# A change to a kernel

A Trainium2 kernel in raw Bass. Each change is traced through the code before it is run; then its result is given, and at the end why.

## The inputs

From the reference program:

~~~python
kernel_name = 'mk_metaformer_d1_conv_nchw256_225dac'
_drawn_inputs = setup_inputs
def setup_inputs(seed: int = 0):
    np.random.seed(seed)
    _w = jnp.asarray
    def _rec_inputs():
        import jax
        import jax.numpy as jnp
        _gk = jax.random.key(seed)
        x = -0.000125 + 0.9999 * jax.random.normal(jax.random.fold_in(_gk, 1), (32, 256, 64, 64), jnp.float32)
        return x
    x = _rec_inputs()
    def _L0_conv_setup():
        import jax, jax.numpy as jnp
        import numpy as np
        K = 2
        LAMBDA_ALPHA = 1.0
        LAMBDA_BETA = 0.5
        key = jax.random.key(seed)
        k1, k2, k3, k4, k5 = jax.random.split(key, 5)
        bs, C, H, W = (32, 256, 64, 64)
        R = 8
        hid = C // R
        x = jax.random.normal(k1, (bs, C, H, W), dtype=jnp.float32)
        w1 = jax.random.normal(k2, (hid, C), dtype=jnp.float32) * 0.05
        b1 = jnp.zeros((hid,), dtype=jnp.float32)
        w2 = jax.random.normal(k3, (K, 2 * C, hid), dtype=jnp.float32) * 0.05
        b2 = jax.random.normal(k4, (K, 2 * C), dtype=jnp.float32) * 0.05
        return {'x': x, 'w1': w1, 'b1': b1, 'w2': w2, 'b2': b2}
    _L0_conv_all = _L0_conv_setup()
    _L0_conv_in = {k: v for k, v in _L0_conv_all.items() if k in ('w1', 'b1', 'w2', 'b2', )}
    del _L0_conv_all
    def _L0_ffn_setup():
        import jax, jax.numpy as jnp
        import numpy as np
        B, S, D = (8, 4096, 256)
        H = 4 * D
        CAPACITY = 0.5
        key = jax.random.key(seed)
        ks = jax.random.split(key, 6)
        x = jax.random.normal(ks[0], (B, S, D), dtype=jnp.float32)
        attention_mask = jnp.zeros((B, 1, 1, S), dtype=jnp.float32)
        wr = jax.random.normal(ks[1], (D, 1), dtype=jnp.float32) * 0.02
        br = jnp.zeros((1,), dtype=jnp.float32)
        w1 = jax.random.normal(ks[2], (D, H), dtype=jnp.float32) * 0.02
        b1 = jnp.zeros((H,), dtype=jnp.float32)
        w2 = jax.random.normal(ks[3], (H, D), dtype=jnp.float32) * 0.02
        b2 = jnp.zeros((D,), dtype=jnp.float32)
        return {'x': x, 'attention_mask': attention_mask, 'wr': wr, 'br': br, 'w1': w1, 'b1': b1, 'w2': w2, 'b2': b2}
    _L0_ffn_all = _L0_ffn_setup()
    _L0_ffn_in = {k: v for k, v in _L0_ffn_all.items() if k in ('attention_mask', 'wr', 'br', 'w1', 'b1', 'w2', 'b2', )}
    del _L0_ffn_all
    return {
        "x": x,
        "L0_conv_w1": _L0_conv_in["w1"],
        "L0_conv_b1": _L0_conv_in["b1"],
        "L0_conv_w2": _L0_conv_in["w2"],
        "L0_conv_b2": _L0_conv_in["b2"],
        "L0_ffn_attention_mask": _L0_ffn_in["attention_mask"],
        "L0_ffn_wr": _L0_ffn_in["wr"],
        "L0_ffn_br": _L0_ffn_in["br"],
        "L0_ffn_w1": _L0_ffn_in["w1"],
        "L0_ffn_b1": _L0_ffn_in["b1"],
        "L0_ffn_w2": _L0_ffn_in["w2"],
        "L0_ffn_b2": _L0_ffn_in["b2"],
    }
def setup_inputs(seed=0):
    import zlib
    import numpy as np
    out = dict(_drawn_inputs(seed))
    spreads = {'L0_conv_b1': (0.0, 0.8), 'L0_ffn_b1': (0.0, 0.8), 'L0_ffn_b2': (0.0, 0.8)}
    factors = {'L0_conv_w1': 8.0,
     'L0_conv_w2': 8.0,
     'L0_conv_b2': 4.316,
     'L0_ffn_wr': 5.84,
     'L0_ffn_w1': 6.815,
     'L0_ffn_w2': 6.354}
    for name, (base, spread) in spreads.items():
        noise = np.random.default_rng([zlib.crc32(name.encode()), seed]).standard_normal(out[name].shape)
        drawn = base * np.exp(spread * noise) if base else spread * noise
        out[name] = jnp.asarray(drawn.astype(out[name].dtype))
    for name, factor in factors.items():
        out[name] = (out[name] * factor).astype(out[name].dtype)
    return out
~~~

## The kernel

This version passes the check below. Parts that the changes do not touch are left out, as marked.

~~~python
from contextlib import ExitStack
from concourse import mybir
from concourse.bass import IndirectOffsetOnAxis
ALU = mybir.AluOpType
ACT = mybir.ActivationFunctionType
F32 = mybir.dt.float32
F32R = mybir.dt.float32r
BF16 = mybir.dt.bfloat16
I32 = mybir.dt.int32
U32 = mybir.dt.uint32
# ... lines 11 to 25 stand in the diff
    slots = {e: [[] for _ in range(2 * steps)] for e in ("SP", "POOL", "PE", "ACT", "DVE")}
    def put(stage, k, **at):
        for engine, step in at.items():
            periods, slot = divmod(int(round(2 * step)), 2 * steps)
            slots[engine][slot].append((stage, -periods, k))
# ... lines 31 to 40 stand in the diff
        put("CV", k, PE=t, ACT=t, DVE=t + 0.5)
    for k in range(chunks):
        t = AT["N2"] + AT["CVd"] * k
# ... lines 44 to 47 left out
    for r in range(8):
        t = AT["TK"] + AT["TKd"] * r
        put("TK", r, DVE=t, PE=t + 0.5)
    put("RANK1", 0, DVE=AT["RANK"], PE=AT["RANK"] + 0.5)
    for i in range(2):
# ... lines 53 to 59 stand in the diff
        put("LT", k, SP=AT["LT"] + AT["LTd"] * k)
        put("N1", k, DVE=AT["N1"] + AT["N1d"] * k)
    for i in range(2):
# ... lines 63 to 72 left out
    put("SE4", 0, DVE=t + 2.5)
    return slots
def bank_uses(plan_, steps, offsets):
# ... lines 76 to 84 stand in the diff
                      ffn_w2, ffn_b2, consts, out):
    IMAGES, C, TOKENS = x.shape
    H = ffn_w1.shape[1]
    HALVES = C // P
    BLOCKS = TOKENS // P
    CHUNK = 512
    CHUNKS = TOKENS // CHUNK
    SLOTS = TOKENS // 2
    CHOSEN = SLOTS - 1
    FCHUNKS = SLOTS // CHUNK
    HB = H // P
    STEPS = FCHUNKS * HB
    KGROUPS = 4
    DIGITS = 15
    ROUNDS = 8
    ROWS = IMAGES * TOKENS
    OFFSET, SCALE, WEIGHT, ROW_ID = C, C + 1, C + 2, C + 3
    ROW = C + EXTRA
# ... lines 103 to 109 left out
    with ctx:
        def sb(name, shape, dt):
            return ctx.enter_context(nc.sbuf_tensor(name, shape, dt))
        def sem(name):
            return ctx.enter_context(nc.semaphore(name))
        X = sb("X", [P, HALVES, X_RING * CHUNK], F32)
# ... lines 116 to 138 stand in the diff
        cb1 = sb("cb1", [P, 1], F32)
        cw2 = sb("cw2", [P, C], F32)
        cb2 = sb("cb2", [P, HALVES, KGROUPS], F32)
        rw = sb("rw", [P, HALVES], F32)
        rb = sb("rb", [P, 1], F32)
        rw_sum = sb("rw_sum", [P, 1], F32)
        rw_c = sb("rw_c", [P, HALVES, 32], F32)
# ... lines 146 to 151 stand in the diff
        offset1 = sb("offset1", [P, BLOCKS], F32)
        mean = [sb(f"mean{n}", [P, BLOCKS], F32) for n in range(2)]
        rstd = [sb(f"rstd{n}", [P, BLOCKS], F32) for n in range(2)]
        z_scale = sb("z_scale", [P, BLOCKS], F32)
        z_offset = sb("z_offset", [P, BLOCKS], F32)
# ... lines 157 to 160 left out
        group_mask = sb("group_mask", [P, KGROUPS], F32)
# ... lines 162 to 176 left out
        incl = [sb(f"incl{i}", [P, BLOCKS], F32) for i in range(2)]
        before = [sb(f"before{i}", [P, BLOCKS], F32) for i in range(2)]
        need = sb("need", [P, 1], F32)
        chosen = incl[0]
        ones_row = sb("ones_row", [P, BLOCKS], F32)
        psum = [ctx.enter_context(nc.psum_tensor(f"psum{i}", [P, 512], F32)) for i in range(8)]
        y_ps, h_ps, aux_ps = psum[0:2], psum[2:4], psum[4:4 + AUX]
        gate_ps = psum[7]
        POOL_COL, SE_COL, LOGIT_COL, LINE_COL = 0, 16, 64, 256
        x_table = [nc.dram_tensor(f"x_table{q}", (SLOTS, ROW), F32).ap() for q in range(TURN)]
        s_const = sem("s_const")
        s_met = sem("s_met")
        s_wload = sem("s_wload")
# ... lines 190 to 215 left out
        s_x2 = sem("s_x2")
        s_logit = sem("s_logit")
        s_line = sem("s_line")
# ... lines 219 to 240 stand in the diff
        FIRST_FULL, N_FULL = 1, IMAGES - AHEAD - 1
        class Period:
            def __init__(self, b, q, offsets, before, used):
# ... lines 244 to 248 left out
            def image(self, off):
                return self.b + off, (self.q + off) % TURN
            def jobs(self, engine, slot):
                return [job for job in PLAN[engine][slot] if job[1] in self.offsets]
# ... lines 253 to 258 left out
            def bank(self, job, h=0):
                return aux_ps[(self.used + self.index(job + (h,))) % AUX]
# ... lines 261 to 285 left out
        def settled(eng):
            eng.sem_inc(s_met, 1)
        def later(b, least):
# ... lines 289 to 318 stand in the diff
                sp.dma_start(x_table[q][SLOTS - 1:SLOTS, C:ROW], spare[0:1, :]).then_inc(s_zrow, DMA)
            sp.wait_ge(s_zrow, 2 * TURN * DMA)
            def period(p):
                for slot in range(2 * STEPS):
                    for kind, off, k in p.jobs("SP", slot):
                        b, q = p.image(off)
                        if kind == "LT":
                            if later(b, TURN):
                                if k == 0:
                                    sp.wait_ge(s_scat, DMA * BLOCKS * (b - TURN + 1))
                                    settled(sp)
                                sp.wait_ge(s_dense[k], DMA * (b - TURN + 1))
                                settled(sp)
                            elif b == 1 and k == 0:
                                sp.wait_ge(s_wsplit, 2)
                                settled(sp)
                            load_tokens(b, q, k)
                        elif kind == "LX":
                            if later(b, 1) or k >= X_RING:
                                sp.wait_ge(s_logit, CHUNKS * b + k - X_RING + 1)
                                settled(sp)
# ... lines 340 to 346 stand in the diff
                        elif kind == "RL":
# ... lines 348 to 363 stand in the diff
            def stage(p, job):
                kind, off, k = job
                b, q = p.image(off)
                if kind == "SC":
# ... lines 368 to 374 stand in the diff
                            x_table[q], IndirectOffsetOnAxis(ap=index[:, j:j + 1], axis=0), T[q][:, j, :], None,
                            bounds_check=CHOSEN - 1, oob_is_err=False).then_inc(s_scat, DMA)
                elif kind == "FS":
                    if k == 0:
                        for c in range(CHUNKS):
                            pool.wait_ge(s_dense[c], DMA * (b + 1))
# ... lines 381 to 391 stand in the diff
                        stage(p, job)
# ... lines 393 to 399 stand in the diff
                                       start=(h == 0), stop=(h == HALVES - 1))
            rws.then_inc(s_rws, 1)
            def flip_block(out, src, **flags):
                return nc.tensor.matmul(out, src, ident[:], is_transpose=True, skip_group_check=True, **flags)
            def bank_of(p, job, h):
                last = p.bank_before(job + (h,))
                if last is not None:
                    kind, off, k, i = last
                    b = p.b + off
                    if kind == "N2":
                        pe.wait_ge(s_copied, 2 * CHUNKS * b + 2 * k + i + 1)
                    elif kind == "CV":
                        pe.wait_ge(s_max, 2 * CHUNKS * b + 2 * k + i + 1)
                    elif kind == "NORM":
                        pe.wait_ge(s_sums, 2 * b + i + 1)
                    elif kind == "TK":
# ... lines 416 to 421 stand in the diff
            def flatten(b, k):
                pe.wait_ge(s_flat, CHUNKS * b + k + 1)
                col = LOGIT_COL + 4 * k
                return nc.tensor.matmul(gate_ps[:, col:col + 4], lines[:], pick[:], start=True, stop=True)
            def stage(p, job):
                kind, off, k = job
                b, q = p.image(off)
                if kind == "NORM":
                    for h in range(2):
                        bank = bank_of(p, job, h)
                        for c in range(CHUNKS // 2):
                            chunk = CHUNKS // 2 * h + c
                            pe.wait_ge(s_norm, CHUNKS * b + chunk + 1)
                            for i in range(4):
                                m = nc.tensor.matmul(bank[32 * i:32 * (i + 1), 0:C], ones_c[:],
                                                     T[q][:, 4 * chunk + i, 0:C], start=(c == 0),
                                                     stop=(c == CHUNKS // 2 - 1), tile_position=(0, 32 * i),
                                                     skip_group_check=True)
# ... lines 440 to 470 left out
                elif kind == "N2":
                    pe.wait_ge(s_x2, 2 * CHUNKS * b + 2 * k + 2)
                    for i in range(2):
                        bank = bank_of(p, job, i)
# ... lines 475 to 482 left out
                    for h in range(HALVES):
                        for j in range(4):
                            m = nc.tensor.matmul(gate_ps[32 * j:32 * (j + 1), LINE_COL:LINE_COL + P], rw_c[:, h, :],
                                                 X[:, h, tokens(4 * (k % X_RING) + j, P)], start=(h == 0),
                                                 stop=(h == HALVES - 1), tile_position=(0, 32 * j),
                                                 skip_group_check=True)
                    m.then_inc(s_logit, 1)
                elif kind == "LF":
                    flatten(b, CHUNKS - 1).then_inc(s_line, 1)
                elif kind == "TK":
                    pe.wait_ge(s_cnt, (ROUNDS + 1) * b + k + 1)
                    nc.tensor.matmul(bank_of(p, job, 0)[:, 0:DIGITS], ones_b[:], count[:],
                                     start=True, stop=True).then_inc(s_tot, 1)
# ... lines 496 to 504 stand in the diff
                    for h in range(HALVES):
                        bank = bank_of(p, job, h)
                        for i in range(4):
# ... lines 508 to 513 stand in the diff
                    pe.wait_ge(s_xslo, 2 * FCHUNKS * p.b + 2 * f + 2)
                if s >= 2 or -1 in p.offsets:
                    pe.wait_ge(s_g, STEPS * p.b + s - 1)
                n = 0
                for half in range(HALVES):
                    for w, v in ((w1_hi, xs_hi), (w1_lo, xs_hi), (w1_hi, xs_lo)):
                        m = nc.tensor.matmul(bank[:], w[:, half, h * P:(h + 1) * P], v[f % 2][:, half, :],
                                             start=(n == 0), stop=(n == 5))
# ... lines 522 to 539 stand in the diff
                for s in range(STEPS):
                    if ffn:
# ... lines 542 to 552 left out
        def _(act):
            def stage(p, job):
                kind, off, k = job
                b, q = p.image(off)
                if kind == "N2":
                    for i in range(2):
                        n = 2 * k + i
                        act.wait_ge(s_tok, 2 * CHUNKS * b + n + 1)
# ... lines 561 to 564 left out
                elif kind == "NORM":
                    if k == 0:
                        act.wait_ge(s_mom, b + 1)
                    for j in range(4 * k, 4 * k + 4):
                        row = T[q][:, j, 0:C]
                        a = nc.scalar.activation(row, row, ACT.Identity, bias=offset1[:, j:j + 1],
                                                 scale=rstd[0][:, j:j + 1])
                    a.then_inc(s_norm, 1)
                elif kind == "SE1":
                    act.wait_ge(s_hid, b + 1)
                    nc.scalar.activation(hid[:], gate_ps[:, SE_COL:SE_COL + 1], ACT.Relu, bias=cb1[:, 0:1],
                                         scale=1.0 / TOKENS).then_inc(s_hidr, 1)
                elif kind == "SE3":
                    act.wait_ge(s_pre, b + 1)
                    nc.scalar.activation(delta[:], pre[:], ACT.Tanh, scale=0.5).then_inc(s_delta, 1)
                elif kind == "CV":
                    if k == 0:
                        act.wait_ge(s_coef, b + 1)
                    for h in range(HALVES):
                        act.wait_ge(s_cv, 2 * CHUNKS * b + 2 * k + h + 1)
                        if k:
                            act.wait_ge(s_x2, 2 * CHUNKS * b + 2 * k + h - 1)
# ... lines 587 to 614 stand in the diff
        def _(dve):
            chain = {"before": 0, "here": 0}
            def mark(ins):
                chain["here"] += 1
                ins.then_inc(s_chain, 1)
                return chain["before"] + chain["here"]
            def link(ins):
                dve.wait_ge(s_chain, mark(ins))
            nc.vector.memset(ones_f[:], 1.0)
            nc.vector.memset(ones_sq, 1.0)
# ... lines 625 to 633 stand in the diff
            dve.wait_ge(s_rws, 1)
            link(nc.vector.tensor_scalar(rw_sum[:], aux_ps[0][:, 0:1], -1.0, None, ALU.mult))
# ... lines 636 to 647 stand in the diff
                for _ in range(steps):
                    link(nc.vector.tensor_tensor(a, r, r, ALU.mult))
# ... lines 650 to 690 left out
            def stage(p, job):
                kind, off, k = job
                b, q = p.image(off)
                if kind == "N1":
                    dve.wait_ge(s_xt[k], DMA * (b + 1))
                    for j in range(4 * k, 4 * k + 4):
                        ins = nc.vector.bn_stats(stats[0][:, j, :], T[q][:, j, 0:C])
                    if k == CHUNKS - 1:
                        ins.then_inc(s_stat[0], 1)
                elif kind == "N2":
                    for n in (2 * k, 2 * k + 1):
                        dve.wait_ge(s_copied, 2 * CHUNKS * b + n + 1)
                        for j in (2 * n, 2 * n + 1):
                            ins = nc.vector.bn_stats(stats[1][:, j, :], T[q][:, j, 0:C])
                    if k == CHUNKS - 1:
                        ins.then_inc(s_stat[1], 1)
                elif kind == "N1M" and k == 0:
                    moments(0, b, EPS_C)
                elif kind == "N1M":
                    newton(0, 2)
                    nc.vector.scalar_tensor_tensor(offset1[:], mean[0][:], -1.0, rstd[0][:],
                                                   ALU.mult, ALU.mult).then_inc(s_mom, 1)
                elif kind == "SUM":
                    for h in range(2):
                        dve.wait_ge(s_part, 2 * b + h + 1)
                        nc.vector.tensor_copy(sums[:, h, :], p.bank(("NORM", off, 0), h)[:, 0:C]).then_inc(s_sums, 1)
                elif kind == "ZS":
                    if k == 0:
                        dve.wait_ge(s_zc, b + 1)
                    for j in range(4 * k, 4 * k + 4):
# ... lines 721 to 727 stand in the diff
                elif kind == "SE2":
                    dve.wait_ge(s_hidr, b + 1)
                    nc.vector.tensor_scalar(hid4[:], group_mask[:], hid[:, 0:1], None, ALU.mult).then_inc(s_hid4, 1)
                elif kind == "SE3":
                    dve.wait_ge(s_se, b + 1)
                    nc.vector.tensor_tensor(
                        pre[:],
                        gate_ps[:, SE_COL + 1:SE_COL + 1 + 2 * KGROUPS].rearrange("p (h k) -> p h k", h=HALVES),
                        cb2[:], ALU.add).then_inc(s_pre, 1)
                elif kind == "SE4":
# ... lines 738 to 741 left out
                    nc.vector.scalar_tensor_tensor(coef[:, :, 3], delta[:, :, 3], 0.5, coef[:, :, 1],
                                                   ALU.mult, ALU.subtract).then_inc(s_coef, 1)
                elif kind == "CV":
                    for h in range(HALVES):
                        dve.wait_ge(s_branch, 2 * CHUNKS * b + 2 * k + h + 1)
                        nc.vector.scalar_tensor_tensor(branch[h][:], p.bank(job, h)[:], coef[:, h, 0:1],
                                                       branch[h][:], ALU.mult, ALU.max).then_inc(s_max, 1)
                    dve.wait_ge(s_xin[k % X_RING], DMA * (CHUNKS // X_RING * b + k // X_RING + 1))
                    for h in range(HALVES):
                        at = X[:, h, tokens(k % X_RING)]
                        dve.wait_ge(s_max, 2 * CHUNKS * b + 2 * k + h + 1)
                        nc.vector.scalar_tensor_tensor(at, branch[h][:], coef[:, h, 1:2], at,
                                                       ALU.add, ALU.add).then_inc(s_x2, 1)
                elif kind == "N2M" and k == 0:
                    moments(1, b, EPS_T)
                elif kind == "N2M" and k == 1:
                    newton(1, 2)
# ... lines 759 to 765 stand in the diff
                    link(nc.vector.tensor_tensor(T[q][:, :, SCALE], r, inv, ALU.mult))
                    nc.vector.scalar_tensor_tensor(T[q][:, :, OFFSET], m, -1.0, T[q][:, :, SCALE],
                                                   ALU.mult, ALU.mult).then_inc(s_zc, 1)
                elif kind == "N2M":
                    round_keys(b, q)
                elif kind == "TK":
# ... lines 772 to 786 left out
                    with nc.allow_low_precision("counts up to 32 are exact in bfloat16"):
                        nc.vector.tensor_reduce(count[:], above[:], AX_X, ALU.add).then_inc(s_cnt, 1)
                elif kind == "RANK1":
                    digit_found(p, off, b, ROUNDS - 1)
                    nc.vector.tensor_scalar(gt_eq[:, 0, :], low_key[:], base[0][:, 0:1], None, ALU.is_gt)
                    nc.vector.tensor_scalar(gt_eq[:, 1, :], low_key[:], base[0][:, 0:1], None,
# ... lines 793 to 809 stand in the diff
                        ins = nc.vector.tensor_tensor(before[i][:], tmp[i][:], ranks[:, n:n + BLOCKS], ALU.add)
                    ins.then_inc(s_before, 1)
                    dve.wait_ge(s_before, b + 1)
                elif kind == "RANK2":
# ... lines 814 to 821 left out
                    if later(b, 1):
                        dve.wait_ge(s_scat, DMA * BLOCKS * b)
# ... lines 824 to 847 stand in the diff
                    chain["before"] = chain["first"] + chain.get("each", 0) * (p.b - FIRST_FULL)
                    chain["here"] = 0
                elif p.b == FIRST_FULL + N_FULL:
                    chain["before"], chain["here"] = chain["first"] + chain["each"] * N_FULL, 0
                if type(p.b) is int and p.b == -2:
                    split_weights()
# ... lines 854 to 861 stand in the diff
                    chain["each"] = chain["here"]
            run(dve, period)
def kernel(x, L0_conv_w1, L0_conv_b1, L0_conv_w2, L0_conv_b2, L0_ffn_attention_mask, L0_ffn_wr, L0_ffn_br,
# ... lines 865 to 868 left out
    images, channels, height, width = x.shape
    n_tokens = height * width
    blocks = n_tokens // P
    relu_h = L0_conv_w1.shape[0]
    groups = P // relu_h
    a = {k: np.asarray(v) for k, v in (
        ("w1", L0_conv_w1), ("b1", L0_conv_b1), ("w2", L0_conv_w2), ("b2", L0_conv_b2), ("wr", L0_ffn_wr),
        ("br", L0_ffn_br), ("f1", L0_ffn_w1), ("fb1", L0_ffn_b1), ("f2", L0_ffn_w2), ("fb2", L0_ffn_b2))}
# ... lines 877 to 891 stand in the diff
        "x_tokens": xc.reshape(images, channels, blocks, P).transpose(0, 3, 2, 1),
        "conv_w1": np.tile(a["w1"].T, (1, groups)),
        "conv_b1": np.tile(a["b1"], groups)[:, None],
        "conv_w2": a["w2"].reshape(2, channels, 2, relu_h).transpose(0, 2, 3, 1).reshape(P, channels),
        "conv_b2": a["b2"].reshape(2, channels // P, P, 2).transpose(2, 1, 0, 3).reshape(P, -1, groups),
        "router_w": a["wr"].reshape(-1, P).T,
        "router_b": np.tile(a["br"], P)[:, None],
# ... lines 899 to 905 stand in the diff
    from concourse import mybir as _mybir
    nc = bacc.Bacc("TRN2", target_bir_lowering=False, num_devices=1, dynamic_dma_scratch_size=4096)
# ... lines 908 to 912 left out
    rows = r.results[0]["out"].reshape(images, P, blocks, channels)
    return rows.transpose(0, 3, 2, 1).reshape(images, channels, height, width)
~~~

## The check

Each version is built for the chip and then run in the instruction-level simulator with its race detector on. The run must end, and the outputs must be finite and agree with the reference within bounds. A version can fail by a data race, a semaphore race, a deadlock, NaN or inf, wrong values, a read of memory that it has not written, or a refusal by the build. The simulator fills memory that was never written with NaN and refuses most reads of bytes that still belong to an earlier tile.

## Change 1, to the kernel above

~~~diff
--- before.py
+++ after.py
@@ -11,15 +11,17 @@
 AX_X = mybir.AxisListType.X
 P = 128
 DMA = 16
-LAG = 2
-G_RING = 3
+LAG = 3
+G_RING = 2
+HI_RING = 4
+LO_RING = 3
 AUX = 3
 TURN = 3
 X_RING = 4
 EXTRA = 4
 EPS_C = 1e-6
 EPS_T = 1e-5
-AT = dict(LT=-88.5, LTd=2, N1=-84, N1d=2, N1M=-68.5, NORM=-67, NORMd=1.1, SUM=-58, SE=-57.5,
+AT = dict(LT=-92.5, LTd=2, N1=-88, N1d=2, N1M=-72.5, NORM=-70.5, NORMd=1.5, SUM=-58, SE=-57.5,
           CV=-54, N2=-52.5, CVd=2.5, LX=-61, N2M=-33.5, TK=-31, TKd=1.4, ZS=-31.5, ZSd=1.5, RANK=-19.8,
           SC=-17.5, SCd=1.0)
 def plan(chunks, fchunks, steps):
@@ -31,10 +33,11 @@
     hb = steps // fchunks
     for f in range(fchunks):
         t = hb * f
-        put("RL", f, SP=t - 4 if f == 0 else t - 5)
+        put("RL", f, SP=t - 4 if f == 0 else t - 6)
         put("XN", f, ACT=t - 2.5)
         put("XT", f, PE=t - 1.5, ACT=t - 1.5, DVE=t - 1)
-        put("FS", f, POOL=t + hb + 2.5)
+        put("YT", f, ACT=t + hb + LAG - 0.5, PE=t + hb + LAG + 0.5, DVE=t + hb + LAG + 1)
+        put("FS", f, POOL=t + hb + LAG + 2)
     for k in range(chunks):
         t = AT["CV"] + AT["CVd"] * k
         put("LX", k, SP=AT["LX"] + AT["CVd"] * k)
@@ -53,7 +56,7 @@
         put("RANK2", i, DVE=AT["RANK"] + 1 + 0.5 * i)
     for k in range(chunks):
         t = AT["ZS"] + AT["ZSd"] * k
-        put("ZS", k, DVE=t)
+        put("ZS", k, **{"DVE" if k < chunks // 2 else "ACT": t})
         put("DO", k, SP=t + 2)
         put("SC", k, POOL=AT["SC"] + AT["SCd"] * k)
     for k in range(chunks):
@@ -76,9 +79,9 @@
     uses = []
     for slot in range(2 * steps):
         for job in plan_["PE"][slot]:
-            if job[1] in offsets and job[0] in ("XT", "N2", "CV", "NORM"):
+            if job[1] in offsets and job[0] in ("XT", "YT", "N2", "CV", "NORM", "RANK1"):
                 uses += [job + (h,) for h in range(2)]
-            elif job[1] in offsets and job[0] in ("TK", "RANK1"):
+            elif job[1] in offsets and job[0] == "TK":
                 uses.append(job + (0,))
     return uses
 def metaformer_kernel(nc, x, x_tokens, conv_w1, conv_b1, conv_w2, conv_b2, router_w, router_b, ffn_w1, ffn_b1,
@@ -116,23 +119,22 @@
         T = [sb(f"T{q}", [P, BLOCKS, ROW], F32) for q in range(TURN)]
         w1_hi = sb("w1_hi", [P, HALVES, H], F32R)
         w1_lo = sb("w1_lo", [P, HALVES, H], F32R)
-        w2 = sb("w2", [P, HB, C], F32)
+        w2_hi = sb("w2_hi", [P, HB, C], F32R)
+        w2_lo = sb("w2_lo", [P, HB, C], F32R)
         g = [sb(f"g{r}", [P, CHUNK], F32) for r in range(G_RING)]
-        rows = [sb(f"rows{r}", [P, 4, ROW], F32) for r in range(2)]
-        row_id = [sb(f"row_id{r}", [P, 4], U32) for r in range(2)]
+        g_hi = [sb(f"g_hi{r}", [P, CHUNK], F32R) for r in range(HI_RING)]
+        g_lo = [sb(f"g_lo{r}", [P, CHUNK], F32R) for r in range(LO_RING)]
+        rows = [sb(f"rows{f}", [P, 4, ROW], F32) for f in range(FCHUNKS)]
         un = sb("un", [P, 4, C], F32)
+        y_chan = un[:].rearrange("p i c -> p (i c)").rearrange("p (h t) -> p h t", h=HALVES)
         xs_hi = [sb(f"xs_hi{r}", [P, HALVES, CHUNK], F32R) for r in range(2)]
         xs_lo = [sb(f"xs_lo{r}", [P, HALVES, CHUNK], F32R) for r in range(2)]
-        y_out = [sb(f"y_out{r}", [P, 4, C], F32) for r in range(2)]
         branch = [sb(f"branch{r}", [P, CHUNK], F32) for r in range(2)]
         ident = sb("ident", [P, P], F32)
         tri = sb("tri", [P, P], BF16)
         digits = sb("digits", [P, 4, DIGITS], F32)
         ones_f = sb("ones_f", [P, 1], F32)
         ones_b = sb("ones_b", [P, P], BF16)
-        ones_r = sb("ones_r", [P, P], F32R)
-        b2_pair = sb("b2_pair", [P, 2 * C], F32R)
-        pair_mask = sb("pair_mask", [P, 2], F32)
         spare = sb("spare_row", [P, EXTRA], F32)
         out_row = sb("out_row", [P, BLOCKS], F32)
         cw1 = sb("cw1", [P, HALVES, P], F32)
@@ -146,6 +148,7 @@
         pick = sb("pick", [P, 4], F32)
         lines = sb("lines", [P, P], F32)
         fb1 = sb("fb1", [P, HB], F32)
+        fb2 = sb("fb2", [P, HALVES], F32)
         stats = [sb(f"stats{n}", [P, BLOCKS, 6], F32) for n in range(2)]
         norm_tmp = [sb(f"norm_tmp{i}", [P, BLOCKS], F32) for i in range(4)]
         tmp = [sb(f"tmp{i}", [P, BLOCKS], F32) for i in range(3)]
@@ -219,22 +222,27 @@
         s_flat = sem("s_flat")
         s_keys = sem("s_keys")
         s_zc = sem("s_zc")
-        s_zs = sem("s_zs")
+        s_zd = sem("s_zd")
+        s_za = sem("s_za")
         s_cnt = sem("s_cnt")
         s_tot = sem("s_tot")
         s_before = sem("s_before")
         s_index = sem("s_index")
         s_scat = sem("s_scat")
-        s_rows = [sem(f"s_rows{r}") for r in range(2)]
+        s_rows = [sem(f"s_rows{f}") for f in range(FCHUNKS)]
         s_un = sem("s_un")
         s_xs = sem("s_xs")
         s_xshi = sem("s_xshi")
         s_xslo = sem("s_xslo")
         s_h = sem("s_h")
         s_g = sem("s_g")
+        s_ghi = sem("s_ghi")
+        s_glo = sem("s_glo")
         s_mm2 = sem("s_mm2")
+        s_ychan = sem("s_ychan")
+        s_ytok = sem("s_ytok")
         s_y = sem("s_y")
-        s_fs = [sem(f"s_fs{r}") for r in range(2)]
+        s_fs = [sem(f"s_fs{f}") for f in range(FCHUNKS)]
         s_chain = sem("s_chain")
         block = ctx.enter_context(nc.Block())
         TAIL = 8
@@ -289,30 +297,30 @@
             return type(b) is not int or b >= least
         def tokens(k, n=CHUNK):
             return slice(k * n, (k + 1) * n)
-        def g_place(q, s):
-            return (q * STEPS + s) % G_RING
+        def place(q, s, ring):
+            return (q * STEPS + s) % ring
         stage_area = T[1][:].rearrange("p j c -> p (j c)")
         w1_raw = stage_area[:, 0:HALVES * H].rearrange("p (h m) -> p h m", h=HALVES)
+        w2_raw = stage_area[:, HALVES * H:HALVES * H + HB * C].rearrange("p (h c) -> p h c", h=HB)
         ones_sq = stage_area[:, 6 * H:6 * H + P]
         tri_f = stage_area[:, 6 * H + P:6 * H + 2 * P]
-        b2_raw = stage_area[:, 6 * H + 2 * P:6 * H + 2 * P + 2 * C]
         @block.sync
         def _(sp):
             def load_tokens(b, q, k):
                 sp.dma_start(T[q][:, 4 * k:4 * k + 4, 0:C], x_tokens[b, :, 4 * k:4 * k + 4, :]).then_inc(s_xt[k], DMA)
             n = 0
             for dst, width in ((ident[:], P), (tri_f, P), (digits[:].rearrange("p k d -> p (k d)"), 4 * DIGITS),
-                               (group_mask[:], KGROUPS), (pair_mask[:], 2), (spare[:], EXTRA), (out_row[:], BLOCKS), (pick[:], 4)):
+                               (group_mask[:], KGROUPS), (spare[:], EXTRA), (out_row[:], BLOCKS), (pick[:], 4)):
                 sp.dma_start(dst, consts[:, n:n + width]).then_inc(s_const, DMA)
                 n += width
             for dst, src in ((cw1[:], conv_w1.rearrange("(h p) m -> p h m", p=P)), (cb1[:], conv_b1),
                              (cw2[:], conv_w2), (cb2[:], conv_b2), (rw[:], router_w), (rb[:], router_b),
-                             (fb1[:], ffn_b1), (b2_raw, ffn_b2)):
+                             (fb1[:], ffn_b1), (fb2[:], ffn_b2)):
                 sp.dma_start(dst, src).then_inc(s_const, DMA)
             sp.dma_start(w1_raw, ffn_w1.rearrange("(h p) m -> p h m", p=P)).then_inc(s_wload, DMA)
-            sp.dma_start(w2[:], ffn_w2.rearrange("(h p) m -> p h m", p=P)).then_inc(s_wload, DMA)
+            sp.dma_start(w2_raw, ffn_w2.rearrange("(h p) m -> p h m", p=P)).then_inc(s_wload, DMA)
             sp.wait_ge(s_zero, 2)
-            sp.wait_ge(s_const, 16 * DMA)
+            sp.wait_ge(s_const, 15 * DMA)
             settled(sp)
             for q in range(TURN):
                 sp.dma_start(x_table[q][SLOTS - 1:SLOTS, 0:C], un[0:1, 0, :]).then_inc(s_zrow, DMA)
@@ -340,7 +348,7 @@
                             sp.dma_start(X[:, :, tokens(k % X_RING)], xT[b, :, :, tokens(k)]
                                          ).then_inc(s_xin[k % X_RING], DMA)
                         elif kind == "DO":
-                            sp.wait_ge(s_zs, CHUNKS * b + k + 1)
+                            sp.wait_ge(s_zd if k < CHUNKS // 2 else s_za, CHUNKS // 2 * b + k % (CHUNKS // 2) + 1)
                             settled(sp)
                             sp.dma_start(oT[b, :, 4 * k:4 * k + 4, :], T[q][:, 4 * k:4 * k + 4, 0:C]
                                          ).then_inc(s_dense[k], DMA)
@@ -348,16 +356,16 @@
                             if k == 0:
                                 sp.wait_ge(s_scat, DMA * BLOCKS * (b + 1))
                                 settled(sp)
-                            if later(b, 1) or k >= 2:
-                                sp.wait_ge(s_y, 2 * (FCHUNKS * b + k - 1))
+                            if later(b, 1):
+                                sp.wait_ge(s_fs[k], DMA * 4 * b)
                                 settled(sp)
-                            sp.dma_start(rows[k % 2][:], x_table[q][k * CHUNK:(k + 1) * CHUNK, :]
-                                         .rearrange("(p i) c -> p i c", i=4)).then_inc(s_rows[k % 2], DMA)
+                            sp.dma_start(rows[k][:], x_table[q][k * CHUNK:(k + 1) * CHUNK, :]
+                                         .rearrange("(p i) c -> p i c", i=4)).then_inc(s_rows[k], DMA)
             run(sp, period)
             for k in range(CHUNKS):
                 sp.wait_ge(s_dense[k], DMA * IMAGES)
-            for r in range(2):
-                sp.wait_ge(s_fs[r], DMA * 4 * (FCHUNKS // 2) * IMAGES)
+            for f in range(FCHUNKS):
+                sp.wait_ge(s_fs[f], DMA * 4 * IMAGES)
         @block.gpsimd
         def _(pool):
             nc.gpsimd.memset(un[:], 0.0).then_inc(s_zero, 1)
@@ -368,7 +376,10 @@
                     if k == 0:
                         pool.wait_ge(s_index, b + 1)
                         settled(pool)
-                        pool.wait_ge(s_zs, CHUNKS * (b + 1))
+                        pool.wait_ge(s_zd, CHUNKS // 2 * (b + 1))
+                        settled(pool)
+                    if k >= CHUNKS // 2:
+                        pool.wait_ge(s_za, CHUNKS // 2 * b + k - CHUNKS // 2 + 1)
                         settled(pool)
                     for j in range(4 * k, 4 * k + 4):
                         pool.indirect_dma_start(
@@ -381,11 +392,11 @@
                             settled(pool)
                     pool.wait_ge(s_y, 2 * (FCHUNKS * b + k + 1))
                     settled(pool)
-                    r = k % 2
                     for i in range(4):
+                        row_id = rows[k][:, i, ROW_ID:ROW_ID + 1].bitcast(U32)
                         pool.indirect_dma_start(
-                            out, IndirectOffsetOnAxis(ap=row_id[r][:, i:i + 1], axis=0), y_out[r][:, i, :], None,
-                            bounds_check=ROWS - 1, oob_is_err=False).then_inc(s_fs[r], DMA)
+                            out, IndirectOffsetOnAxis(ap=row_id, axis=0), rows[k][:, i, 0:C], None,
+                            bounds_check=ROWS - 1, oob_is_err=False).then_inc(s_fs[k], DMA)
             def period(p):
                 for slot in range(2 * STEPS):
                     for job in p.jobs("POOL", slot):
@@ -393,7 +404,7 @@
             run(pool, period)
         @block.tensor
         def _(pe):
-            pe.wait_ge(s_const, DMA * 16)
+            pe.wait_ge(s_const, DMA * 15)
             pe.wait_ge(s_wsplit, 1)
             for h in range(HALVES):
                 rws = nc.tensor.matmul(aux_ps[0][:, 0:1], ones_sq, rw[:, h:h + 1],
@@ -416,6 +427,8 @@
                         pe.wait_ge(s_cnt, (ROUNDS + 1) * b + k + 2)
                     elif kind == "RANK1":
                         pe.wait_ge(s_before, b + 1)
+                    elif kind == "YT":
+                        pe.wait_ge(s_y, 2 * FCHUNKS * b + 2 * k + i + 1)
                     else:
                         pe.wait_ge(s_xslo, 2 * FCHUNKS * b + 2 * k + i + 1)
                 return p.bank(job, h)
@@ -496,9 +509,8 @@
                 elif kind == "RANK1":
                     pe.wait_ge(s_cnt, (ROUNDS + 1) * (b + 1))
                     both = gt_eq[:].rearrange("p a j -> p (a j)")
-                    bank = bank_of(p, job, 0)
-                    nc.tensor.matmul(bank[:, 0:2 * BLOCKS], tri[:], both, start=True, stop=True)
-                    nc.tensor.matmul(bank[:, 2 * BLOCKS:4 * BLOCKS], ones_b[:], both,
+                    nc.tensor.matmul(bank_of(p, job, 0)[:, 0:2 * BLOCKS], tri[:], both, start=True, stop=True)
+                    nc.tensor.matmul(bank_of(p, job, 1)[:, 0:2 * BLOCKS], ones_b[:], both,
                                      start=True, stop=True).then_inc(s_tot, 1)
                 elif kind == "XT":
                     pe.wait_ge(s_un, FCHUNKS * b + k + 1)
@@ -508,6 +520,15 @@
                             t = flip_block(bank[:, tokens(i, P)], un[:, i, h * P:(h + 1) * P],
                                            start=(i == 0), stop=True)
                         t.then_inc(s_xs, 1)
+                elif kind == "YT":
+                    pe.wait_ge(s_ychan, HALVES * (FCHUNKS * b + k + 1))
+                    for i in range(2):
+                        bank = bank_of(p, job, i)
+                        for n in range(2):
+                            for h in range(HALVES):
+                                t = flip_block(bank[:, n * C + h * P:n * C + (h + 1) * P],
+                                               y_chan[:, h, tokens(2 * i + n, P)], start=(n + h == 0), stop=True)
+                        t.then_inc(s_ytok, 1)
             def first_product(p, s):
                 h, f, bank = s % HB, s // HB, h_ps[s % 2]
                 if h == 0:
@@ -522,18 +543,15 @@
                         n += 1
                 m.then_inc(s_h, 1)
             def second_product(b, q, s):
-                h, f, r = s % HB, s // HB, g_place(q, s)
-                pe.wait_ge(s_g, STEPS * b + s + 1)
-                for i in range(4):
-                    half = i // 2
-                    if h == 0 and i % 2 == 0:
-                        if later(b, 1) or f > 0:
-                            pe.wait_ge(s_y, 2 * (FCHUNKS * b + f) - 1 + half)
-                        nc.tensor.matmul(y_ps[half][:], ones_r[:], b2_pair[:], start=True, stop=False,
-                                         skip_group_check=True)
-                    m = nc.tensor.matmul(y_ps[half][:, (i % 2) * C:(i % 2 + 1) * C], g[r][:, tokens(i, P)],
-                                         w2[:, h, :], start=False, stop=(h == HB - 1), skip_group_check=True)
-                    if h == HB - 1 and i % 2 == 1:
+                h, f, hi, lo = s % HB, s // HB, g_hi[s % HI_RING], g_lo[place(q, s, LO_RING)]
+                pe.wait_ge(s_glo, STEPS * b + s + 1)
+                for half in range(HALVES):
+                    if h == 0 and (later(b, 1) or f > 0):
+                        pe.wait_ge(s_ychan, HALVES * (FCHUNKS * b + f - 1) + half + 1)
+                    for n, (w, v) in enumerate(((w2_hi, hi), (w2_hi, lo), (w2_lo, hi))):
+                        m = nc.tensor.matmul(y_ps[half][:], w[:, h, half * P:(half + 1) * P], v[:],
+                                             start=(h == 0 and n == 0), stop=(h == HB - 1 and n == 2))
+                    if h == HB - 1:
                         m.then_inc(s_mm2, 1)
             def period(p):
                 ffn = 0 in p.offsets
@@ -587,28 +605,56 @@
                         nc.scalar.activation(branch[h][:], p.bank(job, h)[:], ACT.Identity,
                                              bias=coef[:, h, 3:4], scale=coef[:, h, 2:3]).then_inc(s_branch, 1)
                 elif kind == "XN":
-                    act.wait_ge(s_rows[k % 2], DMA * (FCHUNKS // 2 * b + k // 2 + 1))
+                    act.wait_ge(s_rows[k], DMA * (b + 1))
                     if later(b, 1) or k > 0:
                         act.wait_ge(s_xs, 2 * (FCHUNKS * b + k))
+                    if later(b, 1) or k > 1:
+                        act.wait_ge(s_ytok, 2 * (FCHUNKS * b + k - 1))
                     for i in range(4):
-                        a = nc.scalar.activation(un[:, i, :], rows[k % 2][:, i, 0:C], ACT.Identity,
-                                                 bias=rows[k % 2][:, i, OFFSET:OFFSET + 1],
-                                                 scale=rows[k % 2][:, i, SCALE:SCALE + 1])
+                        a = nc.scalar.activation(un[:, i, :], rows[k][:, i, 0:C], ACT.Identity,
+                                                 bias=rows[k][:, i, OFFSET:OFFSET + 1],
+                                                 scale=rows[k][:, i, SCALE:SCALE + 1])
                     a.then_inc(s_un, 1)
                 elif kind == "XT":
                     for h in range(HALVES):
                         act.wait_ge(s_xs, 2 * FCHUNKS * b + 2 * k + h + 1)
                         nc.scalar.copy(xs_hi[k % 2][:, h, :], p.bank(job, h)[:]).then_inc(s_xshi, 1)
+                elif kind == "YT":
+                    if later(b, 1) or k > 0:
+                        act.wait_ge(s_ytok, 2 * (FCHUNKS * b + k))
+                    if k < FCHUNKS - 1 or not (type(b) is int and b == IMAGES - 1):
+                        act.wait_ge(s_xs, 2 * (FCHUNKS * b + k + 2))
+                    for h in range(HALVES):
+                        act.wait_ge(s_mm2, HALVES * (FCHUNKS * b + k) + h + 1)
+                        nc.scalar.activation(y_chan[:, h, :], y_ps[h][:], ACT.Identity,
+                                             bias=fb2[:, h:h + 1]).then_inc(s_ychan, 1)
+                elif kind == "ZS":
+                    if k == CHUNKS // 2:
+                        act.wait_ge(s_zc, b + 1)
+                    for j in range(4 * k, 4 * k + 4):
+                        row = T[q][:, j, 0:C]
+                        a = nc.scalar.activation(row, row, ACT.Identity, bias=z_offset[:, j:j + 1],
+                                                 scale=z_scale[:, j:j + 1])
+                    a.then_inc(s_za, 1)
             def period(p):
+                ffn = 0 in p.offsets
                 for s in range(STEPS):
-                    if 0 in p.offsets:
+                    fresh = g[place(p.q, s, G_RING)]
+                    if ffn:
                         act.wait_ge(s_h, STEPS * p.b + s + 1)
-                        bank, h = h_ps[s % 2], s % HB
-                        nc.scalar.activation(g[g_place(p.q, s)][:], bank[:], ACT.Gelu_apprx_tanh,
+                        if s >= G_RING or -1 in p.offsets:
+                            act.wait_ge(s_glo, STEPS * p.b + s - G_RING + 1)
+                        h = s % HB
+                        nc.scalar.activation(fresh[:], h_ps[s % 2][:], ACT.Gelu_apprx_tanh,
                                              bias=fb1[:, h:h + 1]).then_inc(s_g, 1)
-                    for job in p.jobs("ACT", 2 * s) + p.jobs("ACT", 2 * s + 1):
+                    for job in p.jobs("ACT", 2 * s):
                         stage(p, job)
-            act.wait_ge(s_const, DMA * 16)
+                    if ffn:
+                        act.wait_ge(s_g, STEPS * p.b + s + 1)
+                        nc.scalar.copy(g_hi[s % HI_RING][:], fresh[:]).then_inc(s_ghi, 1)
+                    for job in p.jobs("ACT", 2 * s + 1):
+                        stage(p, job)
+            act.wait_ge(s_const, DMA * 15)
             act.wait_ge(s_zrow, 2 * TURN * DMA)
             run(act, period)
         @block.vector
@@ -625,9 +671,8 @@
             nc.vector.memset(ones_c[:, 1:32], 0.0)
             nc.vector.memset(ones_c[:, 0:1], 1.0)
             nc.vector.memset(ones_row[:], 1.0)
-            nc.vector.memset(ones_r[:].bitcast(F32), 1.0)
             nc.vector.memset(ones_b[:], 1.0).then_inc(s_zero, 1)
-            dve.wait_ge(s_const, DMA * 16)
+            dve.wait_ge(s_const, DMA * 15)
             nc.vector.memset(rw_c[:, :, 1:32], 0.0)
             nc.vector.tensor_copy(rw_c[:, :, 0], rw[:])
             nc.vector.tensor_copy(tri[:], tri_f).then_inc(s_wsplit, 1)
@@ -636,12 +681,9 @@
             def split_weights():
                 dve.wait_ge(s_wload, 2 * DMA)
                 nc.vector.tensor_copy(w1_hi[:], w1_raw)
-                link(nc.vector.tensor_copy(b2_pair[:], b2_raw))
+                link(nc.vector.tensor_copy(w2_hi[:], w2_raw))
                 nc.vector.tensor_tensor(w1_lo[:], w1_raw, w1_hi[:].bitcast(F32), ALU.subtract)
-                link(nc.vector.tensor_tensor(b2_raw, b2_raw, b2_pair[:].bitcast(F32), ALU.subtract))
-                link(nc.vector.tensor_scalar(b2_raw, b2_raw, pair_mask[:, 1:2], None, ALU.mult))
-                link(nc.vector.scalar_tensor_tensor(b2_pair[:], b2_pair[:].bitcast(F32), pair_mask[:, 0:1], b2_raw,
-                                                    ALU.mult, ALU.add))
+                link(nc.vector.tensor_tensor(w2_lo[:], w2_raw, w2_hi[:].bitcast(F32), ALU.subtract))
                 dve.sem_inc(s_wsplit, 1)
             def newton(n, steps):
                 a, v, u, r = norm_tmp[0][:], norm_tmp[2][:], norm_tmp[3][:], rstd[n][:]
@@ -721,7 +763,7 @@
                         row = T[q][:, j, 0:C]
                         ins = nc.vector.tensor_scalar(row, row, z_scale[:, j:j + 1], z_offset[:, j:j + 1],
                                                       ALU.mult, ALU.add)
-                    ins.then_inc(s_zs, 1)
+                    ins.then_inc(s_zd, 1)
                 elif kind == "SE1":
                     dve.wait_ge(s_pool, b + 1)
                     nc.vector.tensor_copy(pooled[:], gate_ps[:, POOL_COL:POOL_COL + HALVES]).then_inc(s_pooled, 1)
@@ -759,7 +801,8 @@
                 elif kind == "N2M" and k == 2:
                     m, r, inv = mean[1][:], rstd[1][:], norm_tmp[0][:]
                     if later(b, 1):
-                        dve.wait_ge(s_zs, CHUNKS * b)
+                        dve.wait_ge(s_zd, CHUNKS // 2 * b)
+                        dve.wait_ge(s_za, CHUNKS // 2 * b)
                     nc.vector.scalar_tensor_tensor(z_offset[:], m, -1.0, r, ALU.mult, ALU.mult)
                     link(nc.vector.tensor_scalar(z_scale[:], r, 1.0, None, ALU.add))
                     link(nc.vector.reciprocal(inv, z_scale[:]))
@@ -793,17 +836,17 @@
                                             ALU.is_equal).then_inc(s_cnt, 1)
                 elif kind == "RANK2" and k == 0:
                     dve.wait_ge(s_tot, (ROUNDS + 1) * (b + 1))
-                    ranks = p.bank(("RANK1", off, 0))
+                    ranks, totals = p.bank(("RANK1", off, 0)), p.bank(("RANK1", off, 0), 1)
                     for i in range(2):
-                        n = (2 + i) * BLOCKS
-                        ins = nc.vector.tensor_tensor_scan(incl[i][:], ones_row[:], ranks[:, n:n + BLOCKS], 0.0,
+                        n = i * BLOCKS
+                        ins = nc.vector.tensor_tensor_scan(incl[i][:], ones_row[:], totals[:, n:n + BLOCKS], 0.0,
                                                            ALU.mult, ALU.add)
                     link(ins)
                     nc.vector.tensor_scalar(need[:], incl[0][:, BLOCKS - 1:BLOCKS], -1.0, float(CHOSEN),
                                             ALU.mult, ALU.add)
                     for i in range(2):
-                        n = (2 + i) * BLOCKS
-                        ins = nc.vector.tensor_tensor(tmp[i][:], incl[i][:], ranks[:, n:n + BLOCKS], ALU.subtract)
+                        n = i * BLOCKS
+                        ins = nc.vector.tensor_tensor(tmp[i][:], incl[i][:], totals[:, n:n + BLOCKS], ALU.subtract)
                     link(ins)
                     for i in range(2):
                         n = i * BLOCKS
@@ -824,24 +867,24 @@
                     nc.vector.tensor_tensor(index[:], tmp[2][:], tmp[1][:], ALU.add).then_inc(s_index, 1)
                     nc.vector.tensor_scalar(out_row[:], out_row[:], float(TOKENS), None, ALU.add)
                     dve.wait_ge(s_index, b + 1)
+                elif kind == "YT":
+                    for i in range(2):
+                        dve.wait_ge(s_ytok, 2 * (FCHUNKS * b + k) + i + 1)
+                        for n in range(2):
+                            row = rows[k][:, 2 * i + n, 0:C]
+                            ins = nc.vector.scalar_tensor_tensor(
+                                row, p.bank(job, i)[:, n * C:(n + 1) * C], rows[k][:, 2 * i + n, WEIGHT:WEIGHT + 1],
+                                row, ALU.mult, ALU.add)
+                        ins.then_inc(s_y, 1)
                 elif kind == "XT":
                     for h in range(HALVES):
                         dve.wait_ge(s_xshi, 2 * FCHUNKS * b + 2 * k + h + 1)
                         nc.vector.tensor_tensor(xs_lo[k % 2][:, h, :], p.bank(job, h)[:],
                                                 xs_hi[k % 2][:, h, :].bitcast(F32), ALU.subtract).then_inc(s_xslo, 1)
-            def add_rows(b, q, f):
-                r = f % 2
-                if later(b, 1) or f >= 2:
-                    dve.wait_ge(s_fs[r], DMA * 4 * (FCHUNKS // 2 * b + f // 2))
-                nc.vector.tensor_copy(row_id[r][:], rows[r][:, :, ROW_ID].bitcast(U32))
-                for half in range(2):
-                    dve.wait_ge(s_mm2, 2 * (FCHUNKS * b + f) + half + 1)
-                    for n in range(2):
-                        i = 2 * half + n
-                        ins = nc.vector.scalar_tensor_tensor(
-                            y_out[r][:, i, :], y_ps[half][:, n * C:(n + 1) * C], rows[r][:, i, WEIGHT:WEIGHT + 1],
-                            rows[r][:, i, 0:C], ALU.mult, ALU.add)
-                    ins.then_inc(s_y, 1)
+            def low_half(b, q, s):
+                dve.wait_ge(s_ghi, STEPS * b + s + 1)
+                nc.vector.tensor_tensor(g_lo[place(q, s, LO_RING)][:], g[place(q, s, G_RING)][:],
+                                        g_hi[s % HI_RING][:].bitcast(F32), ALU.subtract).then_inc(s_glo, 1)
             def period(p):
                 if p.full:
                     chain.setdefault("first", chain["before"] + chain["here"])
@@ -854,8 +897,10 @@
                 for s in range(STEPS):
                     for job in p.jobs("DVE", 2 * s):
                         stage(p, job)
-                    if s % HB == 1 and (0 if s > HB else -1) in p.offsets:
-                        add_rows(*p.image(0 if s > HB else -1), (s // HB - 1) % FCHUNKS)
+                    if s == 0 and -1 in p.offsets:
+                        low_half(*p.image(-1), STEPS - 1)
+                    if s > 0 and 0 in p.offsets:
+                        low_half(*p.image(0), s - 1)
                     for job in p.jobs("DVE", 2 * s + 1):
                         stage(p, job)
                 if p.full:
@@ -877,15 +922,11 @@
     digits = 15
     last_row = np.zeros((P, EXTRA))
     last_row[:, EXTRA - 1] = 1e9
-    first_two = np.zeros((P, 2))
-    first_two[0, 0] = first_two[1, 1] = 1.0
     consts = np.concatenate([
         np.eye(P), np.triu(np.ones((P, P)), 1),
         np.tile(np.outer([4096, 256, 16, 1], np.arange(1, digits + 1)).reshape(1, -1), (P, 1)),
-        np.kron(np.eye(groups), np.ones((relu_h, 1))), first_two, last_row,
+        np.kron(np.eye(groups), np.ones((relu_h, 1))), last_row,
         np.arange(n_tokens).reshape(P, blocks), np.kron(np.eye(4), np.eye(P // 4)[:, 0:1])], axis=1).astype(np.float32)
-    fb2 = np.zeros((P, 2 * channels), np.float32)
-    fb2[0:2] = np.tile(a["fb2"], (2, 2))
     xc = np.asarray(x).reshape(images, channels, n_tokens)
     arrays = {
         "x": xc,
@@ -899,7 +940,7 @@
         "ffn_w1": a["f1"],
         "ffn_b1": a["fb1"].reshape(-1, P).T,
         "ffn_w2": a["f2"],
-        "ffn_b2": fb2,
+        "ffn_b2": a["fb2"].reshape(-1, P).T,
         "consts": consts,
     }
     arrays = {k: np.ascontiguousarray(v) for k, v in arrays.items()}
~~~

### Trace

1. Hunks in order.
- Constants: `LAG` 2→3, `G_RING` 3→2, new `HI_RING` 4 and `LO_RING` 3; LT, N1, N1M and NORM start earlier.
- Plan: `RL` moves, `YT` is new on ACT, PE and DVE, `FS` moves to t+13, and half of `ZS` goes to ACT.
- `bank_uses`: `YT` and `RANK1` take two aux banks each.
- Buffers: `w2` splits into F32R hi/lo; `g_hi` and `g_lo` are new; `rows` has four buffers; `y_chan` aliases `un`; `y_out`, `row_id`, `ones_r`, `b2_pair` and `pair_mask` go; `fb2` is new.
- Semaphores: `s_zd`, `s_za`, `s_ghi`, `s_glo`, `s_ychan`, `s_ytok`; `s_rows` and `s_fs` become per f.
- SP: constant loads, RL and DO waits. POOL: SC waits, FS source. PE: RANK1, YT, `second_product`. ACT: XN, YT, ZS, gelu plus copy. DVE: split, RANK2, YT, `low_half`. Host: `consts` and `ffn_b2`.

2. Constants. The first loop has ident, tri_f, digits, group_mask, spare, out_row and pick (7), the second has 8, so 15 loads match `15 * DMA` on SP, PE, ACT and DVE. The host concatenation has the same order without `first_two`. `ffn_b2` becomes (2,128).T = [128,2], the shape of `fb2`. These agree.

3. Space, bytes per partition. X 16384, T 99840, w1 16384, w2 16384, g 4096, g_hi 8192, g_lo 6144, rows 16640, un 4096, xs 16384, branch 4096: 208640. Visible small buffers add about 8.5 KB (tables 3768, lines/stats/tmp 3000, norm scalars 896, others), giving about 217000. The declarations at 157 to 160 and 162 to 176 are left out; `sums`, `above` and the keys would put it near 221000 to 222000. Active space is 229376, less the 4096 scratch requested: 225280. An exact total cannot be formed. No overflow is shown.

4. Staging. `w2_raw` spans floats 2048 to 4095 of T[1]; `ones_sq` starts at 6144, so no overlap. LT of image 1 waits `s_wsplit` 2, which follows the linked `w2_lo`. LT at -92.5 is slot 7 at offset 3, the same period as -88.5. `AHEAD` therefore need not change.

5. `un` shared by XN and YT. Could XN k overwrite `y_chan` before the flips? XN k waits `s_ytok` 2*(4b+k-1), which is YT k-2 complete; PE runs that at 8k-4.5 and XN comes at 8k-2.5. Could YT k overwrite `un` before XT k+1 has read it? It waits `s_xs` 2*(4b+k+2), XT k+1 complete, at PE step 8k+6.5, before 8k+10.5. For image 31, k=3 the wait is skipped and no later XT exists. Both directions close.

6. `rows`. RL k waits `s_fs[k]` 64*b, the four scatters of image b-1. For k=3, RL is at 18 and the previous FS at 5; for k=0, RL is at -4 and the previous FS at 13 of that period. YT updates columns 0:C in place after XN read them, and FS waits `s_y`. The row id is read as the same bits as before. Closed by `sp.wait_ge(s_fs[k], DMA * 4 * b)`.

7. `y_ps`. The last h of f is s=8f+7, issued at 8f+10; ACT YT at 8f+10.5 waits `s_mm2`. The next f starts at 8f+11 and waits `s_ychan` 2*(4b+f'-1)+half+1, the evacuation of that same half. Three passes hi·hi, hi·lo, lo·hi start once and stop once per bank. Output is channels by tokens, so `fb2[:, h:h+1]` is a correct per-partition bias.

8. RANK1 and ZS. Totals go to bank 1 at columns 0:64, and RANK2 reads `totals` at n=i*BLOCKS and `ranks` at the same n, matching the writes. `s_zd` and `s_za` each count 4 per image; N2M waits for both before rewriting `z_scale`. DO and SC split their waits the same way.

9. `g` ring of 2. Gelu(s) overwrites g of s-2 and waits `s_glo` 32b+s-1, low_half(s-2) complete, which itself followed `s_ghi` of s-2. At s=0 of a later image it is the previous image's item 30. Closed.

10. `g_hi` ring of 4. Copy(s) overwrites item s-4. DVE's read is covered by the same `s_glo` wait. PE's reader is second_product(s-4), issued at step s-1 with LAG 3. Copy(s) follows gelu(s), which follows `s_h` 32b+s+1, raised by first_product(s), in step s. The Trainium skill (tensor engine page) states that matmuls complete in program order, so item s-4 is finished.

11. `g_lo` ring of 3. low_half(s) runs at DVE step s+1 and writes `g_lo[place(q, s, LO_RING)]`; 96 is a multiple of 3, so the slot's previous holder is item s-3. Its PE reader is second_product(s-3), issued in step s, not s-1. The only wait in `low_half` is `dve.wait_ge(s_ghi, STEPS * b + s + 1)`. By the waits of copy(s) and gelu(s) themselves, that reaches back to first_product(s) and no further.

12. Does first_product(s) follow second_product(s-3) on PE? Lines 542 to 552 are left out. The printed part opens the loop body with a bare `if ffn:`, which suits first_product; second_product must also serve image -1 when `ffn` is false. The old ring of 3 at LAG 2 and the new hi ring of 4 at LAG 3 are both LAG+1, what first-then-second requires. Under that order, with s=3: first_product(3) raises `s_h`, ACT does gelu and copy, DVE writes slot 0, and PE may still be reading slot 0 in second_product(0).

13. Could another DVE wait order it? `s_mm2` rises only at h=7 and is awaited by ACT's YT. DVE waits on PE through TK, CV, XT and YT, but not each step. For s=28 (DVE step 29, reader at PE step 28) the nearest are CV k=7 and YT f=2, with DVE slot 56 and PE slot 55, step 27. Both precede PE step 28. ACT's copy waits only `s_g`. No printed line orders second_product(25) before low_half(28).

14. `second_product` waits `s_glo` s-2, the fill direction; the free direction has no semaphore in any printed line.

15. Weighing. Counts, aliases, ranks and row buffers close; space is close but appears to fit. The one open place is the reuse of `g_lo`, where a ring of LAG slots lacks a wait that its hi sibling gets through its extra slot. It depends on the unseen order inside the PE step, with printed hints favouring first_product first. The forecast is an unordered DVE write against a PE read of `g_lo`, a data race.

Verdict before the run: it fails with a data race (chance of passing: 30 in 100).

### Result

The version failed with a data race.

~~~text
RaceCondition: Single-core race (core 0)
WRITE(g_lo0) without proper synchronization with prior op READ(g_lo0) which is PE instruction #531, but this WRITE is only synchronized with PE instructions through #526.
Prior Instruction I-3430 :  PE Matmult out=[dt.float32@psum1_set:[[512, 128], [1, 512]]] in=[dt.float32r@g_lo0_set:[[512, 128], [1, 512]], dt.float32r@w2_hi_set+128:[[2048, 128], [1, 128]]] start_tensor_calc=False stop_tensor_calc=False tile_size=(128, 128) tile_position=(0, 0) 
Current Instruction I-14955 : DVE TensorTensor wait:S[s_ghi]>=4 out=[dt.float32r@g_lo0_set:[[512, 128], [1, 512]]] in=[dt.float32@g1_set:[[512, 128], [1, 512]], dt.float32@g_hi3_set:[[512, 128], [1, 512]]] op=AluOpType.subtract  update:S[s_glo]++1
~~~

## Trying a fix

Steps 11 to 13 found it: the write on `s_ghi>=4` is `low_half(3)`, and PE #531 is `second_product(0)` reading `g_lo0` into `psum1`. DVE knows PE only through #526. A repair must signal the slot's last read. A fourth `g_lo` buffer would need 2048 more bytes.

~~~diff
--- before.py
+++ after.py
@@ -239,4 +239,5 @@
         s_ghi = sem("s_ghi")
         s_glo = sem("s_glo")
+        s_lofree = sem("s_lofree")
         s_mm2 = sem("s_mm2")
         s_ychan = sem("s_ychan")
@@ -552,4 +553,6 @@
                         m = nc.tensor.matmul(y_ps[half][:], w[:, h, half * P:(half + 1) * P], v[:],
                                              start=(h == 0 and n == 0), stop=(h == HB - 1 and n == 2))
+                        if half == HALVES - 1 and n == 1:
+                            m.then_inc(s_lofree, 1)
                     if h == HB - 1:
                         m.then_inc(s_mm2, 1)
@@ -883,4 +886,6 @@
                                                 xs_hi[k % 2][:, h, :].bitcast(F32), ALU.subtract).then_inc(s_xslo, 1)
             def low_half(b, q, s):
+                if later(b, 1) or s >= LO_RING:
+                    dve.wait_ge(s_lofree, STEPS * b + s - LO_RING + 1)
                 dve.wait_ge(s_ghi, STEPS * b + s + 1)
                 nc.vector.tensor_tensor(g_lo[place(q, s, LO_RING)][:], g[place(q, s, G_RING)][:],
~~~

The matmul at `half == 1`, `n == 1` is the last reader of a `g_lo` slot, so its count reaches `STEPS * b + s - 2` only when item s-3 is free. That matmul carries no other increment. The awaited product needs only `g_lo` of s-3, so no cycle appears. One semaphore and no SBUF are added. The remaining risk is a second fault in the large change, behind an unprinted line or in the space and value checks. Chance of passing: 80 in 100.

The patched version passed the check.

The run confirms that the message is gone and the check passes; the version was not run on a chip. The patch cures the fault and keeps the whole change. It gives up the overlap of `low_half`, and of the DVE work behind it, with the product still reading its slot. "Needs only `g_lo` of s-3" is false: at `h == 0` that product can also wait on `s_ychan`. "Must signal the slot's last read" is too strong: a signal from a later matmul would also order the write, and with a fourth `g_lo` buffer the slot's reader would be `second_product(s-4)`, which the existing chain through `s_h` already covers.

## Why change 1 failed

The rule in the Trainium skill's architecture overview is that engines run in parallel, ordered only by semaphores, and unsynced access is a real hazard. Before the change, `LAG = 2` put the reader of the item being replaced one PE step ahead of the first product whose `s_h` the gelu awaits, so a `g` ring of 3 needed no release wait. A chip could read item 3's low half in item 0's product (not run).

The trace in hindsight. The forecast was right. Step 11 decided it: "PE reader is second_product(s-3), issued in step s, not s-1", with `s_ghi` as the only wait in `low_half`.

Step 12 rested on left-out lines for the order inside a PE step; the instruction numbers in the message support first_product before second_product. Step 13's list of the DVE waits that reach PE is incomplete: the printed wait on `s_tot` in RANK2 is one it leaves out. The message settles the case it reports, with DVE ordered only through PE #526. Step 3 also guessed sizes behind left-out lines; that the version was built and simulated settles that space suffices. The closures in steps 5 to 10 are consistent with the pass of the patched version, which adds only `s_lofree`, its increment and the wait in `low_half`.

To carry over. When a lag and ring depths change together, find for each ring the step of the reader of the item being overwritten, and check that the writer's wait chain reaches past it. Here a ring as deep as the lag needed a release wait or one more slot, while the ring one slot deeper was covered by the wait on `s_h` together with PE's program order.
